# A change to a kernel

A Trainium2 kernel in raw Bass for eight cores. Each change is traced through the code before it is run; then its result is given, and at the end why.

## The inputs

From the reference program:

~~~python
kernel_name = 'mk_hybrid_d1_jaxref_r4_8e6346'
~~~

The reference program's inputs, by name, type and shape, before any split over the cores:

~~~text
L0_attn_a_x: float32 [16, 512, 256]
L0_attn_a_time_maa_x: float32 [1, 1, 256]
L0_attn_a_time_maa_w: float32 [1, 1, 256]
L0_attn_a_time_maa_k: float32 [1, 1, 256]
L0_attn_a_time_maa_v: float32 [1, 1, 256]
L0_attn_a_time_maa_r: float32 [1, 1, 256]
L0_attn_a_maa_w1: float32 [256, 128]
L0_attn_a_maa_w2: float32 [4, 32, 256]
L0_attn_a_decay_w1: float32 [256, 64]
L0_attn_a_decay_w2: float32 [64, 256]
L0_attn_a_time_decay: float32 [1, 1, 256]
L0_attn_a_time_faaaa: float32 [1, 16, 1, 1, 16]
L0_attn_a_Wr: float32 [256, 256]
L0_attn_a_Wk: float32 [256, 256]
L0_attn_a_Wv: float32 [256, 256]
L0_attn_a_Wo: float32 [256, 256]
L0_attn_a_ln_g: float32 [256]
L0_attn_a_ln_b: float32 [256]
L0_attn_b_Wq: float32 [256, 256]
L0_attn_b_Wk: float32 [256, 256]
L0_attn_b_Wv: float32 [256, 256]
L0_attn_b_Wb: float32 [256, 8]
L0_attn_b_ln_w: float32 [256]
L0_attn_b_ln_b: float32 [256]
L0_ffn_router_weight: float32 [16, 256]
L0_ffn_e_bias: float32 [16]
L0_ffn_gate_w: float32 [16, 128, 256]
L0_ffn_up_w: float32 [16, 128, 256]
L0_ffn_down_w: float32 [16, 256, 128]
L0_ffn_sh_gate_w: float32 [256, 256]
L0_ffn_sh_up_w: float32 [256, 256]
L0_ffn_sh_down_w: float32 [256, 256]
~~~

## The kernel

This version passes the check below. Parts that the changes do not touch are left out, as marked.

~~~python
import concourse.bass as bass
from concourse import mybir
from contextlib import ExitStack
CORES, ROWS, T, C = 8, 2, 512, 256
P = 128
NT = T // P
NH = C // P
E, EH = 16, 128
NS = 2
NE = NS + E
SLOTS = 4
RH, RN, RQ = 16, 16, 64
# ... lines 13 to 25 left out
SCHEDULE_1 = """
    norm_x.0 decay_weights mix_in.0 rates_first.0 mix_first.0 squares.0 mix.0.0 mix.0.1 use.0.0 mix.0.2
# ... lines 28 to 106 left out
class Ring:
    def __init__(self, sem, tag, banks, names):
        self.banks, self.turn = banks, {name: n for n, name in enumerate(names)}
        self.filled = sem(f"{tag}_filled")
        self.emptied = [sem(f"{tag}{i}_emptied") for i in range(3)]
# ... lines 112 to 132 left out
def hybrid_layers(nc, x, maa, maa_w1, maa_w2, decay_w1, decay_w2, time_decay, u_col, w_rkvo, ln_a,
# ... lines 134 to 139 left out
    with ctx:
        def sb(name, shape, dt=f32, stack=ctx):
            return stack.enter_context(nc.sbuf_tensor(name, shape, dt))
# ... lines 143 to 186 left out
        class Norms:
            def __init__(self, sem, names):
                self.turn = {name: n + 1 for n, name in enumerate(names)}
                self.var, self.rstd = sem("norm_var"), sem("norm_rstd")
                self.done = [sem(f"normed{row}") for row in range(ROWS)]
# ... lines 192 to 212 left out
        class Ffn:
# ... lines 214 to 216 left out
            def __init__(self, sem, stack, tag, runs, big, first_waits=(), before_route={}, early={}, silu=False):
                self.runs, self.first_waits, self.before_route = runs, first_waits, before_route
                self.s = sem.group("ffn", " ".join(self.PER_RUN))
# ... lines 220 to 320 left out
            def act_route(self, act, k):
                self.wait(act, "lg", k, 1)
                act.activation(self.sc[:, :], CBK[:, 0:NT * E], ACT.Tanh, scale=0.5 / XS).then_inc(self.s["th"], 1)
# ... lines 324 to 326 left out
            def act_gate(self, act, k, e, a):
# ... lines 328 to 336 left out
                else:
                    act.activation(self.th[:, :], GB[:, :], ACT.Tanh, scale=FG[:, e:e + 1]).then_inc(self.s["tanh"], 1)
# ... lines 339 to 400 left out
                if a < NH - 1:
                    if e > 0:
                        self.lo_step(dve, False, k, e - 1)
                    return
                if self.silu:
                    return
                self.wait(dve, "tanh", k, e + 1)
                dve.scalar_tensor_tensor(self.th[:, :], self.th[:, :], 1.0, GB[:, :], ALU.add, ALU.mult)\
                   .then_inc(self.s["gd"], 1)
            def dve_up(self, dve, k, e, a):
                th = self.th[:, :]
                if a < NH - 1:
                    if e >= NS:
                        r = e - NS
                        self.wait(dve, self.gated, k, e + 1)
                        self.wait(dve, f"spread{r % SLOTS}", k, 16 * (r // SLOTS + 1))
                        dve.tensor_tensor(th, th, self.spread[r % SLOTS], ALU.mult).then_inc(self.s["wd"], 1)
                    return
                if e < NS:
                    self.wait(dve, self.gated, k, e + 1)
                else:
                    self.wait(dve, "wd", k, e - NS + 1)
                self.wait(dve, "u", k, e + 1)
                if e >= 1 or k > 0:
                    self.wait(dve, "lo", k, e)
                dve.scalar_tensor_tensor(self.h[:, :], UBK[:, :], self.up_factor[:, e:e + 1], th, ALU.mult, ALU.mult).then_inc(self.s["h"], 1)
            def dve_out(self, dve, k):
                xr = X[self.runs[k][0]]
                for n, bank in enumerate((YA, YB)):
                    self.wait(dve, *(("ya", k, 1), ("dn", k, NE))[n])
                    dve.scalar_tensor_tensor(xr[:, 2 * n:2 * n + 2, :], bank[:, :].rearrange("p (t c) -> p t c", c=C),
                                             FO[:, :], xr[:, 2 * n:2 * n + 2, :], ALU.mult, ALU.add).then_inc(self.s["res"], 1)
            def on_vector(self, dve, link):
                return {"ffn_turn": lambda k: self.dve_turn(dve, k),
                        "rank_groups": lambda k: self.dve_rank_groups(dve, link, k),
                        "rank_experts": lambda k: self.dve_rank_experts(dve, link, k),
                        "weigh": lambda k: self.dve_weigh(dve, link, k),
                        "g": lambda k, e, a: self.dve_gate(dve, k, e, a),
                        "u": lambda k, e, a: self.dve_up(dve, k, e, a),
                        "d": lambda k, e, part: self.lo_step(dve, False, k, e) if (e, part) == (NE - 1, 0) else None,
                        "ffn_out": lambda k: self.dve_out(dve, k)}
        with ExitStack() as stack:
            sem = Sems(stack)
            def t(name, shape, dt=f32):
                return sb(name, shape, dt, stack)
            MAA = t("MAA", [P, 5, NH])
            W1, W2 = t("W1", [P, NH, P]), t("W2", [P, C])
            DW1, DWM = t("DW1", [P, NH, 64]), t("DWM", [P, RH])
            UC, UB = t("UC", [P, NH]), t("UB", [P, NH, P])
            WR = t("WR", [P, 4, NH, C])
            LNA = t("LNA", [P, 2, NH])
            GD32, U32 = t("gate_down32", [P, NE * C]), t("up32", [P, NE * C])
            G32, U32v = (w[:, :].rearrange("p (a n) -> p a n", a=NH) for w in (GD32, U32))
            D32 = GD32[:, :].rearrange("p (e n) -> p e n", e=NE)
            wd = WD[:, :, :, :].rearrange("p s e n -> p (s e n)")
            SQ = wd.bitcast(f32).rearrange("p (a n) -> p a n", a=NH)
            SQ16 = wd.bitcast(bf16).rearrange("p (m a n) -> p m a n", m=2, a=NH)
            ONE = t("one", [P, 1], bf16)
            WARM = t("warm", [P, 2])
            N2, RN_, NM = (t(n, [P, 2 * NE]) for n in ("norm2", "rnorm", "norm"))
            MX, MB = t("mx", [2 * NE, 1]), t("mb", [2 * NE, P])
            MS, RS, NN, RR = (t(n, [P, 2 * NE]) for n in ("ms", "rs", "nn", "rr"))
            DM, DX, DSQ, DR = (t(n, [P, 1]) for n in ("dm", "dx", "dsq", "dr"))
            DM2 = t("dm2", [P, NH])
            DXB = t("dxb", [1, P])
            XT, XX = t("xt", [P, NH, T + 1]), t("xx", [P, NH, T])
            TM, DT = t("tm", [P, T]), t("dt", [P, T])
            XF = t("xf", [P, 2, NH, T])
            u32_parts = [U32[:, n * NH * T:(n + 1) * NH * T] for n in range(3)]
            KK, VV = ([t(n, [P, NT, C])[:, :, :], u32_parts[m].rearrange("p (t c) -> p t c", c=C)]
                      for m, n in enumerate(("k", "v")))
            RT = [t("rT", [P, NH, T])[:, :, :], u32_parts[2].rearrange("p (a t) -> p a t", a=NH)]
            WE, DEC, WS = ([t(f"{n}{row}", shape) for row in range(ROWS)] for n, shape in (
                ("we", [P, NT * RH]), ("dec", [P, 2, NT * RH]), ("ws", [P, NH, NT, 2])))
            WX = [N[row][:, :, :].rearrange("p t c -> p (t c)") for row in range(ROWS)]
            KT, PR = t("kT", [P, NH, T]), t("rk", [P, NH, T])
            RX = t("rx", [P, NH, 8, P])
            WM, EW = t("wm", [P, 2, 512]), t("ew", [P, 2, 2, 512])
            KWP = t("kwp", [P, 2, C])
            S = t("s", [P, 2, NH, P])
# ... lines 481 to 487 stand in the diff
            w = sem.group("w", "sq norm root pow turn max rs scaled hi lo dn dsq most dpow dscaled dhi done")
            R = [sem.group(f"r{row}", "xx mixin mixed wx dec prod rx0 rx1 wm used kw s yv yr yn")
                 for row in range(ROWS)]
            norms = Norms(sem, [("x", *s[1:]) if s[0] == "norm_x" else ("y", *s[1:]) for s in ORDER_1
                                if s[0] in ("norm_x", "project_y")])
            def fills(step):
                name, n = step[0], step[1:]
                return {"mix_in": [("x", *n, 0), ("x", *n, 1)], "mix_first": [("m", *n)],
                        "mix": [("mix", *n, 0), ("mix", *n, 1)],
                        "use": [(n[0], fill) for fill in (("dt",), ("k0", "k1"), ("v0", "v1"), ("r0", "r1"))[n[-1] % 4]] if n else [],
                        "decay_rates": [("w", *n)], "decays": [("dec", *n)], "prep": [("kT", *n, 0), ("kT", *n, 1)],
                        "args": [("arg", *n, 0), ("arg", *n, 1)], "scores": [("score", *n, 0), ("score", *n, 1)],
                        "intra": [("diag", *n), ("kv", *n)], "inter": [("y", *n)],
                        "turn_y": [("yT", *n)], "project_y": [("o", *n)]}.get(name) or []
            def fills_of(on_second):
                return [name for s in ORDER_1 for name in fills(s) if on_second_ring(s) == on_second]
            def on_second_ring(step):
                return step[1] == 1 and step[0] in ("mix_in", "mix_first", "mix", "use", "decay_rates", "decays")
            first, second = Ring(sem, "ring", banks[5:], fills_of(False)), Ring(sem, "ffn_ring", banks[:3], fills_of(True))
            def early(row):
                return second if row == 1 else first
            late = first
            ffn = Ffn(sem, stack, "fa", [(0, (norms.done[0], 1 + NT), True)],
                      big=(GD32[:, 0:1024].rearrange("p (a t) -> p a t", a=NH),
                           GD32[:, 1024:2048].bitcast(f16).rearrange("p (s a t) -> p s a t", s=2, a=NH),
                           GD32[:, 2048:3072].bitcast(f16).rearrange("p (b s t) -> p b s t", b=2, s=2),
                           GD32[:, 3072:3584], GD32[:, 3584:4096],
                           [GD32[:, 4096:4608]] + [U32[:, 3072 + n * T:3584 + n * T] for n in range(3)]),
                      first_waits=((w["lo"], 4 * NH), (w["done"], 2), (ld_route, 2 * 16)),
                      before_route={0: lambda pe: second.wait_empty(pe)})
            with nc.Block() as block:
                @block.sync
                def _(sp):
                    sp.dma_start(X[0][:, :, :], x_rows[0]).then_inc(x_in[0], 16)
                    sp.dma_start(CC32[:, :], c32).then_inc(ld_consts, 16)
                    for dst, src in ((MAA[:, :, :], maa.rearrange("p (f a) -> p f a", a=NH)),
                                     (W1[:, :, :], maa_w1.rearrange("(a p) n -> p a n", p=P)),
                                     (W2[:, :], maa_w2.rearrange("f k n -> (f k) n")),
# ... lines 526 to 531 stand in the diff
                        sp.dma_start(dst, src).then_inc(ld_proj, 16)
                    sp.dma_start(G32, gate.rearrange("(a p) n -> p a n", p=P)).then_inc(w_in[0], 16)
                    sp.dma_start(U32v, up.rearrange("(a p) n -> p a n", p=P)).then_inc(w_in[1], 16)
                    sp.dma_start(X[1][:, :, :], x_rows[1]).then_inc(x_in[1], 16)
                    sp.dma_start(WRT[:, :, :], router.rearrange("(a p) n -> p a n", p=P)).then_inc(ld_route, 16)
                    sp.dma_start(EB[:, :], e_bias.unsqueeze(0).to_broadcast([P, E])).then_inc(ld_route, 16)
                    sp.wait_ge(w["hi"], NH)
                    sp.wait_ge(w["lo"], 2 * NH)
                    sp.dma_start(D32, down.rearrange("e p n -> p e n")).then_inc(w_in[2], 16)
                    follow(ORDER_1, ffn.on_sync(sp))
                @block.tensor
                def _(pe):
                    def norms_sum(m):
                        pe.wait_ge(p_zero, 1)
                        pe.wait_ge(w["sq"], NH * (m + 1))
                        for e in range(NE):
                            for a in range(NH):
                                last = pe.matmul(YA[:, m * NE + e:m * NE + e + 1], SQ16[:, m, a, e * EH:e * EH + EH],
                                                 ONE[:, :], start=a == 0, stop=a == NH - 1)
                        last.then_inc(w["norm"], 1)
                    def norms_turn():
                        pe.wait_ge(ld_consts, 16)
                        pe.wait_ge(w["turn"], 1)
                        pe.transpose(YA[0:2 * NE, P:2 * P], NM[:, :], ident[:, :]).then_inc(w["norm"], 1)
                    def norms_max():
                        pe.wait_ge(w["max"], 1)
                        pe.matmul(YA[:, 2 * P:2 * P + 2 * NE], MB[:, :], ident[0:2 * NE, 0:2 * NE], start=True, stop=True)\
                          .then_inc(w["norm"], 1)
                    def down_turn():
                        pe.wait_ge(w["turn"], 2)
                        pe.transpose(YB[0:1, 0:P], DM[:, :], ident[:, :]).then_inc(w["norm"], 1)
                    def down_max():
                        pe.wait_ge(w["max"], 2)
                        pe.matmul(YB[:, P:P + 1], DXB[:, :], ident[0:1, 0:1], start=True, stop=True).then_inc(w["norm"], 1)
                    def mix_in(row):
                        pe.wait_ge(ld_consts, 16)
                        pe.wait_ge(norms.done[row], 1)
                        for a in range(NH):
                            b = early(row).take(pe, ("x", row, a))
                            for i in range(NT):
                                last = pe.transpose(b[:, i * P:i * P + P], N[row][:, i, a * P:a * P + P], ident[:, :])
                            last.then_inc(early(row).filled, 1)
                    def mix_first(row):
                        b = early(row).take(pe, ("m", row))
                        pe.wait_ge(ld_mix, 7 * 16)
                        for a in range(NH):
                            pe.wait_ge(R[row]["mixin"], a + 1)
                            last = pe.matmul(b[:, :], W1[:, a, :], XF[:, 1, a, :], start=a == 0, stop=a == NH - 1)
                        last.then_inc(early(row).filled, 1)
                    def mix(row, f):
                        early(row).released(pe, ("m", row))
                        part = slice(32 * f, 32 * f + 32)
                        for a in range(NH):
                            pe.matmul(early(row).take(pe, ("mix", row, f, a))[:, :], W2[part, a * P:a * P + P], TM[part, :],
                                      start=True, stop=True, tile_position=(32 * f, 0)).then_inc(early(row).filled, 1)
                    def use(row, f):
                        pe.wait_ge(R[row]["mixed"], f + 1)
                        pe.wait_ge(ld_proj, 3 * 16)
                        ring, xf = early(row), XF[:, f % 2, :, :]
                        if f == 0:
                            b = ring.take(pe, (row, "dt"))
                            for a in range(NH):
                                last = pe.matmul(b[0:64, :], DW1[:, a, :], xf[:, a, :], start=a == 0, stop=a == NH - 1)
                            last.then_inc(ring.filled, 1)
                        elif f < 3:
                            for n in range(2):
                                b = ring.take(pe, (row, f"{'_kv'[f]}{n}"))
                                for j in range(2):
                                    i = 2 * n + j
                                    for a in range(NH):
                                        last = pe.matmul(b[:, j * C:j * C + C], xf[:, a, i * P:i * P + P],
                                                         WR[:, f, a, :], start=a == 0, stop=a == NH - 1)
                                last.then_inc(ring.filled, 1)
                        else:
                            for n in range(NH):
                                b = ring.take(pe, (row, f"r{n}"))
                                for a in range(NH):
                                    last = pe.matmul(b[:, :], WR[:, 0, a, n * P:n * P + P], xf[:, a, :],
                                                     start=a == 0, stop=a == NH - 1)
                                last.then_inc(ring.filled, 1)
                    def decay_rates(row):
                        b = early(row).take(pe, ("w", row))
                        pe.wait_ge(d_weights, 1)
                        early(row).released(pe, (row, "dt"))
# ... lines 616 to 665 left out
                    def intra(row, i):
                        b = late.take(pe, ("diag", row, i))
                        pe.wait_ge(d_weights, 1)
# ... lines 669 to 714 left out
                def _(act):
# ... lines 716 to 729 left out
                        act.wait_ge(w["dn"], 2)
                        act.activation(SQ[:, :, :].rearrange("p a n -> p (a n)"), GD32[:, :], ACT.Square).then_inc(w["dsq"], 1)
                    def down_parts(n):
                        half = slice(NE // 2 * n, NE // 2 * (n + 1))
                        act.wait_ge(w["dscaled"], 1)
                        act.copy(WD[:, 0, half, :], D32[:, half, :]).then_inc(w["dhi"], 1)
                    def mix_in(row):
                        if row == 1:
                            act.wait_ge(R[0]["mixed"], 4)
                        for a in range(NH):
                            b = early(row).wait_fill(act, ("x", row, a))
                            act.copy(XT[:, a, 1:T + 1], b[:, :]).then_inc(early(row).empty(("x", row, a)), 1)
                    def mix_first(row):
                        b = early(row).wait_fill(act, ("m", row))
                        act.activation(TM[:, :], b[:, :], ACT.Tanh).then_inc(early(row).empty(("m", row)), 1)
                    def use(row, f):
                        ring = early(row)
                        if f == 0:
                            b = ring.wait_fill(act, (row, "dt"))
                            if row == 0:
                                act.wait_ge(d_weights, 1)
                            act.activation(DT[0:64, :], b[0:64, :], ACT.Tanh).then_inc(ring.empty((row, "dt")), 1)
                            return
                        if row == 1 and f == 1:
                            act.wait_ge(w["lo"], 4 * NH)
                        for n in range(2):
                            name = (row, f"{'_kvr'[f]}{n}")
                            b = ring.wait_fill(act, name)
                            if f < 3:
                                dst = (None, KK, VV)[f][row][:, 2 * n:2 * n + 2, :]
                                act.copy(dst, b[:, :].rearrange("p (t c) -> p t c", c=C)).then_inc(ring.empty(name), 1)
                            else:
                                act.copy(RT[row][:, n, :], b[:, :]).then_inc(ring.empty(name), 1)
                    def decay_rates(row):
                        b = early(row).wait_fill(act, ("w", row))
                        act.activation(WE[row][:, :], b[:, 0:NT * RH], ACT.Exp).then_inc(early(row).empty(("w", row)), 1)
                    def decays(row):
                        b = early(row).wait_fill(act, ("dec", row))
                        act.activation(DEC[row][:, :, :], b[:, 0:128].rearrange("p (a n) -> p a n", a=2), ACT.Exp)\
                           .then_inc(R[row]["dec"], 1)
                        act.activation(WS[row][:, :, :, :].rearrange("p a t c -> p (a t c)"), b[:, 128:144], ACT.Exp)\
                           .then_inc(early(row).empty(("dec", row)), 1)
                    def prep(row):
                        for a in range(NH):
                            b = late.wait_fill(act, ("kT", row, a))
                            if row == 1:
                                act.wait_ge(R[0]["prod"], 1)
                            act.copy(KT[:, a, :], b[:, :]).then_inc(late.empty(("kT", row, a)), 1)
                    def args(row, i):
                        for n in range(2):
                            b = late.wait_fill(act, ("arg", row, i, n))
                            if i >= 2:
                                act.wait_ge(R[row]["used"], i - 1)
                            elif row == 1:
                                act.wait_ge(R[0]["used"], NT - 1 + i)
                            act.activation(EW[:, i % 2, n, :], b[:, :], ACT.Exp).then_inc(late.empty(("arg", row, i, n)), 1)
                    def spread(row, i):
                        if i >= 1:
                            late.wait_fill(act, ("score", row, i - 1, 1))
                        elif row == 1:
                            late.wait_fill(act, ("score", 0, NT - 1, 1))
                        for h in range(8):
                            last = act.activation(RX[:, 1, h, :], RT[row][:, 1, i * P:i * P + P], ACT.Copy,
                                                  scale=K32["heads8"][:, h:h + 1])
                        last.then_inc(R[row]["rx1"], 1)
                    def spread_first(row):
                        act.wait_ge(ld_consts, 16)
                        for n in range(2):
                            early(row).released(act, (row, f"r{n}"))
                        spread(row, 0)
                    def spread_next(row, i):
                        spread(row, i + 1)
                    def turn_y(row, i):
                        b = late.wait_fill(act, ("yT", row, i))
                        for a in range(NH):
                            last = act.activation(YT[:, a * P:a * P + P], b[:, a * P:a * P + P], ACT.Identity,
                                                  bias=LNA[:, 1, a:a + 1], scale=LNA[:, 0, a:a + 1])
                        last.then_inc(late.empty(("yT", row, i)), 1)
                    stages = dict(squares=squares, high=high, down_square=down_square, down_parts=down_parts,
                                  mix_in=mix_in, mix_first=mix_first, use=use, decay_rates=decay_rates, decays=decays,
# ... lines 810 to 816 stand in the diff
                    link = linker(dve, d_chain)
                    def norms_root():
                        dve.wait_ge(w["norm"], 2)
                        dve.tensor_scalar(N2[:, :], YA[:, 0:2 * NE], TINY, None, ALU.max).then_inc(w["root"], 1)
                        dve.wait_ge(w["root"], 1)
                    def norms_turn():
                        dve.wait_ge(w["pow"], 1)
                        dve.tensor_tensor(NM[:, :], N2[:, :], RN_[:, :], ALU.mult).then_inc(w["turn"], 1)
                        dve.wait_ge(w["turn"], 1)
                        dve.tensor_tensor(NN[:, 0:NE], NM[:, 0:NE], NM[:, NE:], ALU.mult)
                        link(dve.tensor_tensor(RR[:, 0:NE], RN_[:, 0:NE], RN_[:, NE:], ALU.mult))
                    def norms_max():
                        dve.wait_ge(w["norm"], 3)
                        link(dve.tensor_reduce(MX[:, :], YA[0:2 * NE, P:2 * P], AX.X, ALU.max))
                        dve.tensor_copy(MB[:, :], MX[:, :].to_broadcast([2 * NE, P])).then_inc(w["max"], 1)
                    def factors():
                        dve.wait_ge(w["norm"], 4)
                        link(dve.tensor_scalar(MS[:, :], YA[:, 2 * P:2 * P + 2 * NE], 1.0 / FULL, None, ALU.mult))
                        link(dve.reciprocal(RS[:, :], MS[:, :]))
                        dve.tensor_scalar(FG[:, :], MS[:, 0:NE], 0.5 / XS, None, ALU.mult)
                        dve.tensor_scalar(FS[:, :], MS[:, 0:NE], 1.0 / XS, None, ALU.mult)
                        link(dve.tensor_tensor(FU[:, :], MS[:, NE:], RR[:, 0:NE], ALU.mult))
                        link(dve.tensor_scalar(FU[:, :], FU[:, :], HS / XS, None, ALU.mult))
                        link(dve.tensor_tensor(FH[:, :], MS[:, 0:NE], MS[:, NE:], ALU.mult))
                        link(dve.tensor_tensor(FH[:, :], FH[:, :], RR[:, 0:NE], ALU.mult))
                        dve.tensor_scalar(FH[:, :], FH[:, :], 0.5 * HS / (XS * XS), None, ALU.mult).then_inc(w["rs"], 1)
                    def down_norms(n):
                        half = slice(NE // 2 * n, NE // 2 * (n + 1))
                        dve.wait_ge(w_in[2], 16)
                        dve.tensor_tensor(D32[:, half, :], D32[:, half, :],
                                          NN[:, half].unsqueeze(2).to_broadcast([P, NE // 2, C]), ALU.mult).then_inc(w["dn"], 1)
                    def down_most(a):
                        dve.wait_ge(w["dsq"], 1)
                        dve.tensor_reduce(DM2[:, a:a + 1], SQ[:, a, :], AX.X, ALU.max).then_inc(w["most"], 1)
                    def down_turn():
                        dve.wait_ge(w["most"], NH)
                        dve.tensor_reduce(DM[:, :], DM2[:, :], AX.X, ALU.max).then_inc(w["turn"], 1)
                    def down_max():
                        dve.wait_ge(w["norm"], 5)
                        link(dve.tensor_reduce(DX[0:1, :], YB[0:1, 0:P], AX.X, ALU.max))
                        link(dve.tensor_scalar(DX[0:1, :], DX[0:1, :], TINY, None, ALU.max))
                        dve.tensor_copy(DXB[:, :], DX[0:1, :].to_broadcast([1, P])).then_inc(w["max"], 1)
                    def down_root():
                        dve.wait_ge(w["norm"], 6)
                        dve.tensor_copy(DSQ[:, :], YB[:, P:P + 1]).then_inc(w["root"], 1)
                    def down_scale():
                        dve.wait_ge(w["dpow"], 1)
                        link(dve.tensor_scalar(DR[:, :], DR[:, :], FULL, None, ALU.mult))
                        dve.tensor_scalar(D32, D32, DR[:, :], None, ALU.mult).then_inc(w["dscaled"], 1)
                        link(dve.reciprocal(FO[:, :], DR[:, :]))
                        dve.tensor_scalar(FO[:, :], FO[:, :], 1.0 / HS, None, ALU.mult)
                    def down_parts(n):
                        half = slice(NE // 2 * n, NE // 2 * (n + 1))
                        dve.wait_ge(w["dhi"], n + 1)
                        dve.tensor_tensor(WD[:, 1, half, :], D32[:, half, :], WD[:, 0, half, :], ALU.subtract).then_inc(w["done"], 1)
                    def decay_weights():
                        dve.wait_ge(ld_consts, 16)
                        dve.wait_ge(ld_mix, 7 * 16)
                        dve.wait_ge(p_zero, 1)
                        dve.memset(XT[:, :, 0:1], 0.0)
                        dve.memset(DT[64:128, :], 1.0)
                        link(dve.tensor_reduce(DWM[0:64, :], DW2.rearrange("p (h n) -> p h n", n=RN), AX.X, ALU.add))
                        link(dve.tensor_reduce(DWM[64:65, :], TD.rearrange("p (h n) -> p h n", n=RN), AX.X, ALU.add))
                        dve.tensor_scalar(DWM[0:64, :], DWM[0:64, :], 1.0 / RN, None, ALU.mult)
                        dve.tensor_scalar(DWM[64:65, :], DWM[64:65, :], 1.0 / RN, None, ALU.mult)
                        for a in range(NH):
                            last = dve.tensor_scalar(UB[:, a, :], K32["same16"][:, :], UC[:, a:a + 1], None, ALU.mult)
                        last.then_inc(d_weights, 1)
                    def norm_x(row):
                        dve.wait_ge(x_in[row], 16)
                        norms.moments(dve, link, row, (0, NT))
                        norms.standardise(dve, row, (0, NT), ("x", row))
                    def mix_in(row):
                        if row == 1:
                            dve.wait_ge(R[0]["mixed"], 4)
                            first.wait_fill(dve, (0, "r1"))
                        dve.wait_ge(ld_mix, 7 * 16)
                        for a in range(NH):
                            early(row).released(dve, ("x", row, a))
                            dve.tensor_tensor(XX[:, a, :], XT[:, a, 0:T], XT[:, a, 1:T + 1], ALU.subtract)\
# ... lines 897 to 982 left out
                    stages = dict(norms_root=norms_root, norms_turn=norms_turn, norms_max=norms_max,
                                  factors=factors, down_norms=down_norms, down_most=down_most, down_turn=down_turn,
                                  down_max=down_max, down_root=down_root, down_scale=down_scale, down_parts=down_parts,
                                  decay_weights=decay_weights, norm_x=norm_x, mix_in=mix_in, mix=mix,
# ... lines 987 to 990 left out
                def _(pool):
# ... lines 992 to 1075 left out
                    pool.memset(WARM[:, :], 0.0).then_inc(warm, 1)
                    pool.memset(ONE[:, :], 1.0)
                    pool.memset(KWP[:, :, :], 0.0)
                    pool.memset(DWM[:, :], 0.0).then_inc(p_zero, 1)
                    pool.wait_ge(p_zero, 1)
# ... lines 1081 to 1085 left out
            sem.end()
        with ExitStack() as stack:
            sem = Sems(stack)
# ... lines 1089 to 1110 left out
            d_chain, vp_zero, warm2 = sem("dve_chain"), sem("values_cleared"), sem("warm_tile2")
            WARM2 = t("warm2", [P, 2])
            ld_delta, ld_eye, stored = sem("delta_loaded"), sem("eye_loaded"), sem("outputs_stored")
            D = [sem.group(f"d{row}", "zero kb vbb ov orr kc sq ss rn kh turn exp a st0 st1 mat inv tst mul "
                                      "tz tld ks vs up s o os") for row in range(ROWS)]
            norms = Norms(sem, [("x", s[1]) if s[0] == "norm_x2" else ("y", s[1], s[2]) for s in ORDER_2
# ... lines 1117 to 1126 left out
            first, second = Ring(sem, "ring", banks[5:], fills_of(False)), Ring(sem, "ffn_ring", banks[:3], fills_of(True))
# ... lines 1128 to 1131 left out
            ffn = Ffn(sem, stack, "fb", [(1, None, True), (0, (norms.done[0], 1 + NT), True), (1, (norms.done[1], 1 + NT), True)],
# ... lines 1133 to 1139 left out
            with nc.Block() as block:
# ... lines 1141 to 1295 left out
                def _(act):
# ... lines 1297 to 1300 left out
                    def project(row, i):
# ... lines 1302 to 1308 left out
                        act.activation(SG[:, i % 2, 0:C], b[:, C:2 * C], ACT.Tanh, scale=0.5)
                        b = early(row).wait_fill(act, ("qb", row, i))
                        act.activation(SG[:, i % 2, C:C + DH], b[:, C:C + DH], ACT.Tanh, scale=0.5)
# ... lines 1312 to 1357 left out
                def _(dve):
                    link = linker(dve, d_chain)
# ... lines 1360 to 1508 left out
            sem.end()
# ... lines 1510 to 1576 left out
~~~

## The check

Each version is built for the chip and then run in the instruction-level simulator with its race detector on. The run must end, and the outputs must be finite and agree with the reference within bounds. A version can fail by a data race, a semaphore race, a deadlock, NaN or inf, wrong values, a read of memory that it has not written, or a refusal by the build. The simulator fills memory that was never written with NaN and refuses most reads of bytes that still belong to an earlier tile. The race detector takes semaphore waits and drains, with what follows from them, as order. Queue order serves between TensorE's matmuls and transposes, except in the row-tile case below; on another engine it does not order a compute instruction's write after an earlier compute instruction's read, whatever the distance. It also counts as data races, when nothing orders them, two engines on one PSUM bank and 32-partition quadrant, reads included; two matmuls from different row tiles of one tiling mode into one bank and quadrant; and two Pool instructions in which different Q7 cores both read or both write the same 16 partitions, the cores being counted from each operand's start partition. A wait on an engine's compute instruction covers its earlier compute instructions. Most reads of SBUF or PSUM bytes last written under another tensor's name are refused, padding included.

## Change 1, to the kernel above

~~~diff
--- before.py
+++ after.py
@@ -481,7 +481,7 @@
             SM, Y, YN, YT, DV = t("sm", [P, NH, P]), t("y", [P, C]), t("yn", [P, C]), t("yT", [P, C]), t("dv", [P, C])
             ystats, ymv, yve = (t(n, [P, NT, k]) for n, k in (("yst", 6), ("ymv", 2), ("yve", 2)))
             DW2, TD = YN[0:64, :], YT[0:1, :]
-            d_chain, p_zero, d_weights, warm = sem("dve_chain"), sem("pool_cleared"), sem("decay_weights"), sem("warm_tile")
+            d_chain, p_zero, d_weights, warm, tables = (sem(n) for n in ("dve_chain", "pool_cleared", "decay_weights", "warm_tile", "tables_loaded"))
             ld_consts, ld_mix, ld_proj, ld_route = (sem("loaded_" + n) for n in ("consts", "mix", "projections", "router"))
             x_in = [sem(f"x{row}_loaded") for row in range(ROWS)]
             w_in = [sem(n) for n in ("gate_loaded", "up_loaded", "down_loaded")]
@@ -526,6 +526,7 @@
                                      (DW1[:, :, :], decay_w1.rearrange("(a p) n -> p a n", p=P)),
                                      (DW2, decay_w2), (TD, time_decay.unsqueeze(0)), (UC[:, :], u_col)):
                         sp.dma_start(dst, src).then_inc(ld_mix, 16)
+                    sp.wait_ge(tables, 1)
                     for dst, src in ((WR[:, :, :, :], w_rkvo.rearrange("f (a p) n -> p f a n", p=P)),
                                      (LNA[:, :, :], ln_a.rearrange("p (f a) -> p f a", a=NH)),
                                      (CC16[:, :], c16)):
@@ -810,7 +811,7 @@
                                   prep=prep, args=args, spread_first=spread_first, spread_next=spread_next, turn_y=turn_y)
                     act.wait_ge(ld_proj, 3 * 16)
                     act.wait_ge(warm, 1)
-                    act.activation(WARM[:, 1:2], WARM[:, 0:1], ACT.Tanh)
+                    act.activation(WARM[:, 1:2], WARM[:, 0:1], ACT.Tanh).then_inc(tables, 1)
                     follow(ORDER_1, ffn.on_scalar(act), stages)
                 @block.vector
                 def _(dve):
~~~

### Trace

1. The diff, hunk by hunk.
 - Hunk 1 adds a fifth semaphore, `tables` ("tables_loaded"), to the line that makes `d_chain`, `p_zero`, `d_weights`, `warm`; the other four keep their names.
 - Hunk 2 adds `sp.wait_ge(tables, 1)` on the sync queue, after the seven `ld_mix` loads and before the three `ld_proj` loads (WR, LNA, CC16).
 - Hunk 3 adds `.then_inc(tables, 1)` to the ScalarE warm activation that writes `WARM[:, 1:2]`.
 - No buffer, bank, shape or index changes.

2. Construction of the semaphore. The old line calls `sem("dve_chain")` and so on; the new one calls the same four strings in the same order and then `sem("tables_loaded")`. The unpacking has five targets and five strings. The name does not repeat `ld_` names, which are "loaded_consts", "loaded_mix", "loaded_projections", "loaded_router". One more semaphore is needed against the 256 on the core, of which some are reserved; the total in use cannot be formed from the printed lines, since `Sems` and `PER_RUN` are left out.

3. Who increments `tables`? Only the activation `act.activation(WARM[:, 1:2], WARM[:, 0:1], ACT.Tanh).then_inc(tables, 1)`. It is a compute increment of 1, and the sync wait asks for 1. The value reaches 1 once that activation completes.

4. What stands in front of that activation on the ScalarE queue? The printed lines directly above it are:
 `act.wait_ge(ld_proj, 3 * 16)`
 `act.wait_ge(warm, 1)`
 The first needs `ld_proj` at 48. The second needs `pool.memset(WARM[:, :], 0.0).then_inc(warm, 1)`; the Pool lines ahead of it are left out.

5. Who increments `ld_proj`? In the printed kernel the loop over WR, LNA and CC16 on the sync queue does `sp.dma_start(dst, src).then_inc(ld_proj, 16)`, three trips: 16, 32, 48. No other printed line increments it. The count 3 * 16 used by ScalarE and by TensorE's `use` equals exactly these three loads.

6. Running the sync queue from the start:
 - X[0] load, `x_in[0]` to 16.
 - CC32 load, `ld_consts` to 16.
 - Seven loads, `ld_mix` to 112.
 - `sp.wait_ge(tables, 1)`: `tables` is 0 and the sync queue stops here.
 At this point `ld_proj` is 0, because none of its three loads has been issued. A DMA's wait is held on the issuing sequencer, so nothing behind the wait on this queue is issued.

7. Running the ScalarE queue from the start: the stage functions above are only definitions, and `follow` runs them after the warm activation. The queue comes to `act.wait_ge(ld_proj, 3 * 16)` with `ld_proj` at 0 and stops. The activation that would raise `tables` is behind this wait.

8. Can the circle be broken? Sync waits for `tables` from ScalarE; ScalarE waits for `ld_proj` from sync. Could hidden ScalarE lines (716 to 729) carry another increment of `tables`? The name is new in this diff, and the diff increments it once only, so no omitted line refers to it. Could another queue issue loads on `ld_proj`? The three loads already supply the full 48 that the waits ask for, and the omitted Pool lines 992 to 1075 are not shown. A second source of 48 would make `use` on TensorE pass before WR landed, which contradicts the role of the wait there. The circle therefore stays closed.

9. Does the rest stall or finish? VectorE can run `decay_weights` and `norm_x.0`, which wait for `ld_mix`, `ld_consts` and `x_in[0]` among others. TensorE can turn x in `mix_in(0)`, filling the first ring. The evacuation `act.copy(XT[:, a, 1:T + 1], b[:, :])` is on ScalarE behind the stuck wait, so `mix_in` on VectorE, which calls `early(row).released(dve, ("x", row, a))`, cannot go on. TensorE's `use(0, 0)` also needs `ld_proj` at 48. Every engine ends waiting.

10. Other failure kinds before the stall. The increment on the activation is legal, and the moved loads would only come later, so no new access is unordered. `tables` is raised once and waited on once. Nothing reads WR, LNA or CC16 early, since TensorE and ScalarE never get past `ld_proj` and VectorE stops in `mix_in`.

11. Weighing: the sync wait on `tables` and the ScalarE wait on `ld_proj` stand ahead of each other's producer, on every schedule, in straight-line code with no condition. The forecast is a deadlock in the first block, with the three projection loads never issued and the warm activation never run.

Verdict before the run: it deadlocks (chance of passing: 2 in 100).

### Result

The version deadlocked.

~~~text
DeadlockException: Deadlock detected!
simulate(): machine quiescent with 25 timeline(s) still parked — deadlock:
  core 0 I-118: parked on SemWait { wait: SyncWait { sync_type: semaphore, id: 132, ant_name: Some("r0_mixin"), wait_mode: sem_ge_imm, wait_value: Some(1), wait_reg: None }, receive_overhead_ns: 29 }
  core 0 I-1574: parked on SemWait { wait: SyncWait { sync_type: semaphore, id: 107, ant_name: Some("loaded_projections"), wait_mode: sem_ge_imm, wait_value: Some(48), wait_reg: None }, receive_overhead_ns: 4 }
  core 0 I-1971: parked on SemWait { wait: SyncWait { sync_type: semaphore, id: 166, ant_name: Some("ring0_emptied"), wait_mode: sem_ge_imm, wait_value: Some(1), wait_reg: None }, receive_overhead_ns: 7 }
[cut]
~~~

## Trying a fix

Steps 6 to 8 found this circle. I-1574, `loaded_projections` at 48, is ScalarE's wait; `r0_mixin` and `ring0_emptied` at 1 follow downstream. The sync wait falls in the cut part. With the sync wait left in its place ahead of the projection loads, ScalarE must raise `tables` before waiting for `ld_proj`; removing `sp.wait_ge(tables, 1)` would undo the change.

~~~diff
--- before.py
+++ after.py
@@ -810,7 +810,7 @@
                                   mix_in=mix_in, mix_first=mix_first, use=use, decay_rates=decay_rates, decays=decays,
                                   prep=prep, args=args, spread_first=spread_first, spread_next=spread_next, turn_y=turn_y)
-                    act.wait_ge(ld_proj, 3 * 16)
                     act.wait_ge(warm, 1)
                     act.activation(WARM[:, 1:2], WARM[:, 0:1], ACT.Tanh).then_inc(tables, 1)
+                    act.wait_ge(ld_proj, 3 * 16)
                     follow(ORDER_1, ffn.on_scalar(act), stages)
                 @block.vector
~~~

The warm activation now needs only `warm`, so `tables` reaches 1, sync issues the three projection loads and `ld_proj` reaches 48. The ScalarE wait still precedes `follow`, so `LNA` stays covered. The activation touches only `WARM`. The risk is in left-out lines: Pool may likely hold a wait before the `WARM` memset, or the fifth semaphore may exceed a total. Neither looks probable, so the version should pass. Chance of passing: 95 in 100.

The patched version passed the check.

The pass confirms that raising `tables` before the wait for `ld_proj` breaks the circle; the patched version was not run on a chip. The patch cures the fault, keeps the added sync wait and gives up none of the change. The message names no engine for I-1574, and TensorE's `use` waits for the same count. But the park on `r0_mixin` at 1 shows that TensorE had not passed `mix_first`, which stands before `use` in its queue. Of the printed waits for that count, only ScalarE's fits.

## Why change 1 failed

The rule comes from the code, with the Trainium skill's DMA page: a semaphore wait is held by the issuing sequencer before dispatch, so the loads written behind it are not issued either. Before the change the sync queue reached the projection loads without waiting on ScalarE, so ScalarE's wait could stand ahead of the warm activation. A chip would hang too, as the debugging page's unsatisfiable set of semaphore waits; not run there.

The trace in hindsight. The forecast was right, and steps 4 to 8 decided it. One step overstates: step 9's "Every engine ends waiting" covers Pool, whose lines are mostly left out; the visible message names 3 of 25 parked timelines and no engine. Step 8 leaned on left-out Pool lines for a second source of `ld_proj` and inferred its absence from the wait in `use`; the park on that semaphore settles that doubt. Step 9's stop of VectorE in `mix_in` agrees with the park on "ring0_emptied". For TensorE it names only `use(0, 0)`, although `mix_first` waits earlier with `pe.wait_ge(R[row]["mixin"], a + 1)`, which fits the park on "r0_mixin". It also leaves out that `decay_weights` waits for `p_zero` from Pool. The patched version bears the steps out: with the warm activation ahead of ScalarE's wait, the run ends and passes.

To carry over. When a wait is added to a queue that issues loads, list the loads behind it and check that the instruction raising the awaited semaphore does not itself stand, directly or through other engines, behind a wait for one of those loads.
